# A change to a kernel

A Trainium2 kernel in raw Bass. Each change is traced through the code before it is run; then its result is given, and at the end why.

## The inputs

The reference program's inputs, by name, type and shape:

~~~text
L0_attn_x: float32 [8, 256, 128]
L0_attn_Wqkv: float32 [128, 384]
L0_attn_bqkv: float32 [384]
L0_attn_Wout: float32 [128, 128]
L0_attn_bout: float32 [128]
L0_attn_omega: float32 [2, 16, 8, 32]
L0_attn_quad_nodes: float32 [2]
L0_attn_quad_weights: float32 [2]
L0_ffn_wqkv: float32 [2, 128, 1536]
L0_ffn_q_scale: float32 [2, 64]
L0_ffn_k_scale: float32 [2, 64]
L0_ffn_wo: float32 [2, 512, 128]
L0_ffn_ln_g: float32 [2, 128]
L0_ffn_ln_b: float32 [2, 128]
L0_ffn_w1: float32 [2, 128, 682]
L0_ffn_b1: float32 [2, 682]
L0_ffn_w2: float32 [2, 341, 128]
L0_ffn_b2: float32 [2, 128]
~~~

## The kernel

This version passes the check below. Parts that the changes do not touch are left out, as marked.

~~~python
from contextlib import ExitStack
import concourse.bass as bass
import numpy as np
from concourse import mybir
P = 128
F32 = mybir.dt.float32
BF16 = mybir.dt.bfloat16
ALU = mybir.AluOpType
ACT = mybir.ActivationFunctionType
AXX = mybir.AxisListType.X
BATCH, SEQ, CH = 8, 256, 128
TILES = BATCH * SEQ // P
UPS = SEQ // P
DEPTH = 2
A_HEADS, A_DIM, A_M, A_R = 16, 8, 32, 2
A_FEAT = A_R * A_M
PAIRS = A_HEADS // 2
QUAD = 32
GROUPS = A_HEADS // (P // QUAD)
HALF = P // 2
CLIP = 20.0
HEADS, DIM, WIN = 8, 64, 64
INNER = HEADS * DIM
HP = HEADS // 2
QK_SCALE = -8.0
KEYS = 2 * WIN
VCOL = DIM + 1
MASKED = 1e30
HID = CH * 4 * 2 // 3
HCH = -(-HID // P)
HLAST = HID - (HCH - 1) * P
EPS = 1e-5
def shape_constants():
# ... lines 34 to 38 left out
    power = (t - SEQ // 2) / np.float32(WIN // 2)
# ... lines 40 to 52 left out
    masks = np.stack([np.stack([first[:, swap], mask], 1), np.stack([mask[:, swap], mask], 1)], 1)
    masks = np.concatenate([masks, masks])
    s = np.arange(P)
    causal = (s[:, None] <= s[None, :]).astype(np.float32)
    owner = (s[:, None] // A_DIM == np.arange(A_HEADS)[None, :]).astype(np.float32)
# ... lines 58 to 63 left out
def build(nc, x, Wqkv, bqkv, Wout, bout, omega, nodes, weights, wqkv, q_scale, k_scale, wo, ln_g, ln_b,
          w1, b1, w2, b2, c_rot_cos, c_rot_sin, c_masks, c_ident, c_causal, c_owner, c_node, out):
    with ExitStack() as ctx:
        def sb(name, shape, dt=F32):
            return ctx.enter_context(nc.sbuf_tensor(name, shape, dt))
        def sem(name):
            return ctx.enter_context(nc.semaphore(name))
        x1 = sb("x1", [P, TILES, CH])
        xc = sb("xc", [P, TILES, CH])
        ident = sb("ident", [P, P])
        ident_bf = sb("ident_bf", [P, P], BF16)
        causal = sb("causal", [P, P])
        owner = sb("owner", [P, A_HEADS])
        node_sel = sb("node_sel", [P, A_R])
        rot_cos = sb("rot_cos", [P, UPS, 2, DIM])
        rot_sin = sb("rot_sin", [P, UPS, 2, DIM])
        masks_f = sb("masks_f", [P, 2, 2, KEYS])
        masks = sb("masks", [P, 2, 2, HP, KEYS], BF16)
        a_wqkv = sb("a_wqkv", [P, 3 * CH])
        a_bqkv = sb("a_bqkv", [P, 3 * CH])
        a_wout = sb("a_wout", [P, CH])
        a_bout = sb("a_bout", [P, CH])
        omega_rows = sb("omega_rows", [P, A_R, A_M])
        omega_pad = sb("omega_pad", [P, A_HEADS, A_FEAT])
        quad = sb("quad", [P, 2, A_R])
        quad_t = sb("quad_t", [P, 8, A_R])
        feat_sel = sb("feat_sel", [P, 2, A_R])
        feat_bias = sb("feat_bias", [P, 2])
        feat_ends = sb("feat_ends", [P, 2])
        power = sb("power", [P, 4])
        x_st6 = sb("x_st6", [P, TILES, 6])
        x_st2 = sb("x_st2", [P, TILES, 2])
        x_rstd = sb("x_rstd", [P, TILES])
        st6 = sb("st6", [P, 3, UPS, 6])
        st2 = sb("st2", [P, 3, UPS, 2])
# ... lines 99 to 104 stand in the diff
        a_sq = sb("a_sq", [P, UPS, 2 * CH])
        a_qkn = sb("a_qkn", [P, UPS, 2 * CH])
        a_qkT = sb("a_qkT", [P, 2, 2, SEQ])
        a_exp = sb("a_exp", [P, 2, 4 * SEQ])
        a_f = sb("a_f", [P, 2, 4 * SEQ])
        a_S = sb("a_S", [P, 2, 4, SEQ + P])
        a_vz = sb("a_vz", [P, 3, UPS, A_HEADS, QUAD])
        a_oT = sb("a_oT", [P, 2, GROUPS, SEQ])
        a_den = sb("a_den", [P, 2, UPS, A_HEADS])
        a_o = sb("a_o", [P, UPS, CH])
        a_oT2 = sb("a_oT2", [P, SEQ])
        a_y = sb("a_y", [P, UPS, CH])
        b_wqkv = sb("b_wqkv", [P, 3 * INNER])
        b_wo = sb("b_wo", [P, HP, CH])
# ... lines 119 to 121 left out
        hT = sb("hT", [P, 2, SEQ + 1])
# ... lines 123 to 129 left out
        b_kT = sb("b_kT", [P, HP, 2 * UPS, WIN])
        b_v = sb("b_v", [P, UPS, HEADS, VCOL])
        b_vb = sb("b_vb", [P, UPS, HEADS, VCOL])
# ... lines 133 to 138 left out
        c_w1 = sb("c_w1", [P, 2, HCH * P])
        c_w2 = sb("c_w2", [P, HCH, CH])
        c_b1 = sb("c_b1", [P, 2, HCH])
        c_b2 = sb("c_b2", [P, CH])
        c_lg = sb("c_lg", [P, 1])
        c_lb = sb("c_lb", [P, 1])
        c_x = sb("c_x", [P, UPS, CH])
        c_hn = sb("c_hn", [P, UPS, CH])
        c_hT = sb("c_hT", [P, SEQ])
        c_st6 = sb("c_st6", [P, UPS, 6])
        c_st2 = sb("c_st2", [P, UPS, 2])
        c_rstd = sb("c_rstd", [P, UPS])
        c_gelu = sb("c_gelu", [P, HCH, SEQ])
        c_act = sb("c_act", [P, HCH, SEQ])
        f_y = sb("f_y", [P, TILES, CH])
        f_st6 = sb("f_st6", [P, TILES, 6])
        f_st2 = sb("f_st2", [P, TILES, 2])
# ... lines 156 to 163 stand in the diff
        out_stored = sem("out_stored")
        a_zeroed = sem("a_zeroed")
        zeroed = sem("zeroed")
        prep_dve = sem("prep_dve")
        root_in = sem("root_in")
        root_ready = sem("root_ready")
        quad_logs_in = sem("quad_logs_in")
        quad_logs = sem("quad_logs")
        feat_bias_ready = sem("feat_bias_ready")
        feat_ends_exp = sem("feat_ends_exp")
        prep_done = sem("prep_done")
        masks_ready = sem("masks_ready")
        x_var = sem("x_var")
        x_rstd_ready = sem("x_rstd_ready")
        a_var = [sem("a_var_out"), sem("a_var_in2")]
        a_rstd = [sem("a_rstd_out"), sem("a_rstd_in2")]
        a_ss_ready = sem("a_ss_ready")
        a_rn_ready = sem("a_rn_ready")
        den_ready = sem("den_ready")
        xn_ready = sem("xn_ready")
# ... lines 184 to 189 stand in the diff
        aqkn_ready = sem("aqkn_ready")
        aqkT_ps = sem("aqkT_ps")
        aqkT_sb = sem("aqkT_sb")
        feat_ps = sem("feat_ps")
        feat_exp = sem("feat_exp")
        feat_clip = sem("feat_clip")
        aS_ps = sem("aS_ps")
        aS_upper = sem("aS_upper")
        aS_diag = sem("aS_diag")
# ... lines 199 to 208 left out
        tables_ready = sem("tables_ready")
# ... lines 210 to 217 left out
        hT_sb = sem("hT_sb")
        q_ps = sem("q_ps")
# ... lines 220 to 251 left out
        gelu_sb = sem("gelu_sb")
        act_ready = sem("act_ready")
        xb_ready = sem("xb_ready")
        w2_ps = sem("w2_ps")
        f_var = sem("f_var")
# ... lines 257 to 268 stand in the diff
        STEPS_B = TILES
        STEPS_C = BATCH
# ... lines 271 to 276 stand in the diff
            return flat(xt(buf, b, u))
# ... lines 278 to 294 stand in the diff
                sp.dma_start(qk_scale[:, l, 0, :], q_scale[l].partition_broadcast(P)).then_inc(const_loaded, 16)
                sp.dma_start(qk_scale[:, l, 1, :], k_scale[l].partition_broadcast(P)).then_inc(const_loaded, 16)
            def attn_weights(l):
                if l:
                    sp.wait_ge(wo_ps, l * STEPS_B)
                sp.dma_start(b_wqkv[:], wqkv[l]).then_inc(attn_w_loaded, 16)
                sp.dma_start(b_wo[:], wo[l].rearrange("(k p) n -> p k n", p=P)).then_inc(attn_w_loaded, 16)
            def ffn_weights(l):
                if l:
                    sp.wait_ge(xc_ready, (l + 1) * STEPS_C)
                    sp.wait_ge(fhnT_sb, l * STEPS_C)
                    sp.wait_ge(gelu_sb, l * STEPS_C)
                    sp.wait_ge(xb_ready, l * STEPS_C)
                else:
                    sp.wait_ge(zeroed, ZEROED)
                for g in range(2):
                    sp.dma_start(c_w1[:, g, 0:HID], w1[l][:, g * HID:(g + 1) * HID]).then_inc(ffn_w_loaded, 16)
                    for c in range(HCH):
                        n = P if c < HCH - 1 else HLAST
                        at = g * HID + c * P
                        sp.dma_start(c_b1[0:n, g, c:c + 1], b1[l][at:at + n].unsqueeze(1)).then_inc(ffn_w_loaded, 16)
                sp.dma_start(c_w2[:, 0:HCH - 1, :],
                             w2[l][0:(HCH - 1) * P].rearrange("(k p) n -> p k n", p=P)).then_inc(ffn_w_loaded, 16)
                sp.dma_start(c_w2[0:HLAST, HCH - 1, :], w2[l][(HCH - 1) * P:HID]).then_inc(ffn_w_loaded, 16)
                sp.dma_start(c_b2[:], b2[l].partition_broadcast(P)).then_inc(ffn_w_loaded, 16)
                sp.dma_start(c_lg[:], ln_g[l].unsqueeze(1)).then_inc(ffn_w_loaded, 16)
                sp.dma_start(c_lb[:], ln_b[l].unsqueeze(1)).then_inc(ffn_w_loaded, 16)
            def values_beside(l, i):
                m, u = l * STEPS_B + i, i % UPS
                sp.wait_ge(v_sb, m + 1)
                if m:
                    sp.wait_ge(vb_sb, 32 * m)
                else:
                    sp.wait_ge(zeroed, B_SET)
                for here, at in ((slice(0, WIN), u), (slice(WIN, P), 1 - u)):
                    sp.dma_start(b_vb[here, u], b_v[here, at]).then_inc(vb_sb, 16)
# ... lines 331 to 337 left out
            for f in range(PARTS):
                here = slice(f * TILES // PARTS, (f + 1) * TILES // PARTS)
                sp.wait_ge(f_ready, f + 1)
                sp.dma_start(ov[:, here, :], f_y[:, here, :]).then_inc(out_stored, 16)
            sp.wait_ge(out_stored, PARTS * 16)
        @block.gpsimd
        def _(pool):
            G = nc.gpsimd
# ... lines 346 to 348 left out
            def inverse_root(out, x):
                shape = list(out.shape)
                G.tensor_tensor(x, x, power[:, 2:3].broadcast_to(shape), ALU.add)
                pool.drain()
                return G.tensor_tensor(out, x, power[:, 0:1].broadcast_to(shape), ALU.pow)
            def copied(out, x, b):
                if isinstance(b, int):
                    return G.tensor_tensor(out, x, power[:, 3:4].unsqueeze(2).broadcast_to(list(out.shape)), ALU.add)
                return G.tensor_copy(out, x)
            def inverse_norm(out, x):
                G.tensor_tensor(out, x, power[:, 0:1].broadcast_to(list(out.shape)), ALU.pow)
                pool.drain()
                return G.tensor_scalar(out, out, 1e12, None, ALU.min)
            def a_rstds(i, g):
                pool.wait_ge(a_var[i], g + 1)
                at = i * (1 + g % 2)
                inverse_root(rstd[:, at], st2[:, at, :, 1]).then_inc(a_rstd[i], 1)
# ... lines 366 to 390 stand in the diff
                    for half in range(2):
                        here = slice(half * DIM // 2, (half + 1) * DIM // 2)
# ... lines 393 to 405 stand in the diff
                    pool.wait_ge(b_ss_ready, m + 1)
                    if m:
                        pool.wait_ge(rot_ready, m)
                    inverse_norm(b_rn[:], b_ss[:]).then_inc(b_rn_ready, 1)
                    pool.drain()
# ... lines 411 to 415 left out
                def stream_out(b):
                    copied(c_x[:], xt(xc, b, 0, UPS), b).then_inc(cx_ready, 1)
                    pool.drain()
                    G.tensor_tensor(xt(xc, b, 0, UPS), c_x[:], c_b2[:].unsqueeze(1).broadcast_to([P, UPS, CH]),
                                    ALU.add).then_inc(xb_ready, 1)
                def rstds(m):
                    pool.wait_ge(c_var, m + 1)
                    inverse_root(c_rstd[:], c_st2[:, :, 1]).then_inc(c_rstd_ready, 1)
# ... lines 424 to 442 left out
            for f in range(PARTS + 1):
                if f < PARTS:
                    here = slice(f * TILES // PARTS, (f + 1) * TILES // PARTS)
                    pool.wait_ge(f_var, f + 1)
                    inverse_root(f_rstd[:, here], f_st2[:, here, 1]).then_inc(f_rstd_ready, 1)
                if f >= 1:
                    here = slice((f - 1) * TILES // PARTS, f * TILES // PARTS)
                    pool.wait_ge(f_normed, f)
                    G.tensor_tensor(f_y[:, here, :], f_y[:, here, :], x1[:, here, :], ALU.add).then_inc(f_ready, 1)
        @block.scalar
        def _(act):
            def copy(dst, src):
                return nc.scalar.activation(dst, src, ACT.Copy)
# ... lines 456 to 458 left out
            nc.scalar.activation(quad_t[:, 1], quad_t[:, 0], ACT.Ln).then_inc(quad_logs, 1)
            def a_squares(b):
                act.wait_ge(aqk_sb, (b + 1) * UPS)
                act.wait_ge(a_ss_ready, b)
                nc.scalar.activation(a_sq[:], a_qk[:, b % 2], ACT.Square).then_inc(asq_sb, 1)
            def a_qkT_out(b):
                act.wait_ge(aqkT_ps, b + 1)
                copy(a_qkT[:, b % 2], bank[0][:].rearrange("p (a t) -> p a t", a=2)).then_inc(aqkT_sb, 1)
            def a_features_exp(t):
# ... lines 468 to 470 left out
                nc.scalar.activation(a_exp[:, t % 2], wide[0][:], ACT.Exp, bias=feat_bias[:, 0:1]).then_inc(feat_exp, 1)
# ... lines 472 to 475 left out
            def a_values_out(b, half):
# ... lines 477 to 479 left out
                copy(a_oT[:, b % 2, 2 * half:2 * half + 2],
                     wide[2][:, 512:1024].rearrange("p (g t) -> p g t", t=SEQ)).then_inc(aoT_sb, 1)
            def a_turned_out(b):
                act.wait_ge(ao2_ps, b + 1)
                copy(a_oT2[:], bank[1][:, 0:SEQ]).then_inc(ao2_sb, 1)
            def a_step(g):
                for j in range(4):
                    t = 4 * g + j
                    if t + 1 < 4 * BATCH:
                        a_features_exp(t + 1)
                    if j == 0 and 0 < g <= BATCH:
                        a_values_out(g - 1, 1)
                    if j == 2 and g < BATCH:
                        a_values_out(g, 0)
                    if t < 4 * BATCH:
# ... lines 495 to 514 stand in the diff
                a_step(g)
            act.wait_ge(zeroed, B_SET)
            for l in range(DEPTH):
                def b_shifted(i):
                    b, u = i // UPS % 2, i % UPS
                    act.wait_ge(hT_ps, l * STEPS_B + i + 1)
                    at = u * P
                    copy(hT[0:64, b, at:at + P], wide[0][0:64, 0:P]).then_inc(hT_sb, 1)
                    copy(hT[64:P, b, at + 1:at + 1 + P], wide[0][64:P, 0:P]).then_inc(hT_sb, 1)
# ... lines 524 to 533 left out
                def b_values(i):
# ... lines 535 to 539 left out
                    copy(b_v[:, i % UPS, :, 0:DIM], each).then_inc(v_sb, 1)
                def b_queries(i):
                    act.wait_ge(qT_ps, l * STEPS_B + i + 1)
                    copy(b_qT[:], wide[2][:, 512:1024].rearrange("p (k t) -> p k t", t=P)).then_inc(qT_sb, 1)
# ... lines 544 to 554 left out
                def b_weights_turned(i, half):
                    act.wait_ge(pT_ps, 2 * (l * STEPS_B + i) + half + 1)
                    where = bank[1][:] if half else wide[0][:, 512:1024]
                    copy(b_pT[:, half * HP:(half + 1) * HP], where.rearrange("p (h t) -> p h t", t=P)).then_inc(pT_sb, 1)
# ... lines 559 to 617 left out
        def _(dve):
            V = nc.vector
            def mult(out, a, b):
                return V.tensor_tensor(out, a, b, ALU.mult)
            def stats(tiles, st6, st2, own=True):
                if own:
                    dve.drain()
                for i, t in enumerate(tiles):
                    V.bn_stats(st6[:, i], t)
                dve.drain()
                for i in range(len(tiles)):
                    last = V.bn_aggr(st2[:, i], st6[:, i])
                return last
            def normalised(out, t, i, st2, rstd):
                return V.tensor_scalar(out, t, st2[:, i, 0:1], rstd[:, i:i + 1], ALU.subtract, ALU.mult)
            def then(ins):
                ins.then_inc(prep_dve, 1)
# ... lines 635 to 658 stand in the diff
                dve.wait_ge(asq_sb, b + 1)
# ... lines 660 to 668 stand in the diff
                    mult(a_qkn[:, u].rearrange("p (h d) -> p h d", d=A_DIM),
                         a_qk[:, b % 2, u].rearrange("p (h d) -> p h d", d=A_DIM),
                         r.broadcast_to([P, 2 * A_HEADS, A_DIM])).then_inc(aqkn_ready, 1)
            def a_features_clip(t):
                dve.wait_ge(feat_exp, t + 1)
                V.tensor_scalar(a_f[:, t % 2], a_exp[:, t % 2], feat_ends[:, 0:1], feat_ends[:, 1:2],
                                ALU.max, ALU.min).then_inc(feat_clip, 1)
            def a_scores_diag(t):
                dve.wait_ge(aS_ps, t + 1)
                mult(a_S[:, t % 2, :, 0:SEQ].rearrange("p i (a t) -> p i a t", t=P),
                     wide[1][:].rearrange("p (i a t) -> p i a t", i=4, t=P),
                     causal[:].unsqueeze(1).unsqueeze(1).broadcast_to([P, 4, 2, P])).then_inc(aS_diag, 1)
            def a_outputs(g):
# ... lines 682 to 687 left out
                V.reciprocal(a_den[:, 1], a_den[:, 0]).then_inc(den_ready, 1)
# ... lines 689 to 695 left out
            def a_projected(g):
                dve.wait_ge(ay_ps, g + 1)
                V.tensor_tensor(a_y[:], bank[1][:, 0:SEQ].rearrange("p (u c) -> p u c", u=UPS),
                                a_bout[:].unsqueeze(1).broadcast_to([P, UPS, CH]), ALU.add).then_inc(ay_sb, 1)
                stats([a_y[:, u] for u in range(UPS)], st6[:, 0], st2[:, 0]).then_inc(a_var[0], 1)
            def a_residual(g):
                dve.wait_ge(a_rstd[0], g + 1)
                for u in range(UPS):
                    normalised(a_y[:, u], a_y[:, u], u, st2[:, 0], rstd[:, 0])
                dve.drain()
                V.tensor_tensor(xt(x1, g, 0, UPS), xt(x1, g, 0, UPS), a_y[:], ALU.add)
                at = 1 + g % 2
                stats([one(x1, g, u) for u in range(UPS)], st6[:, at], st2[:, at]).then_inc(a_var[1], 1)
            def a_input2(g):
                dve.wait_ge(a_rstd[1], g + 1)
                for u in range(UPS):
                    ins = normalised(one(xc, g, u), one(x1, g, u), u, st2[:, 1 + g % 2], rstd[:, 1 + g % 2])
                ins.then_inc(xc_ready, 1)
            def a_step(g):
                for j in range(4):
# ... lines 716 to 727 stand in the diff
                        a_outputs(g - 1)
                    if j == 3 and 3 <= g < BATCH + 3:
                        a_input2(g - 3)
                    if t + 1 < 4 * BATCH:
# ... lines 732 to 779 stand in the diff
                    m, at = l * STEPS_B + i, l * UPS + i % UPS
                    if a == 0 and m:
                        dve.wait_ge(rot_ready, m)
                    here = slice(a * INNER, (a + 1) * INNER)
                    mult(b_ra[:, here].rearrange(heads, d=DIM), wide[1][:, here].rearrange(heads, d=DIM),
                         t_cos[:, at, a].unsqueeze(1).broadcast_to([P, HEADS, DIM])).then_inc(k_rot if a else q_rot, 1)
                def b_sine(i, a):
                    m, at = l * STEPS_B + i, l * UPS + i % UPS
                    if a and m:
                        dve.wait_ge(rot_sum, m)
                    here = slice(a * INNER, (a + 1) * INNER)
                    swapped = wide[1][:, here].rearrange(halves, h=HEADS, b=2)[:, :, ::-1, :]
                    mult(b_rb[:, here].rearrange(halves, h=HEADS, b=2), swapped,
                         t_sin[:, at, a].rearrange("p (b d) -> p b d", b=2).unsqueeze(1).broadcast_to(
                             [P, HEADS, 2, DIM // 2])).then_inc(k_rot if a else q_rot, 1)
                def b_squared_norms(i):
# ... lines 796 to 798 left out
                    V.tensor_reduce(out=b_ss[:], in_=b_sq[:].rearrange(heads, d=DIM),
                                    axis=AXX, op=ALU.add).then_inc(b_ss_ready, 1)
                def b_rotated(i):
# ... lines 802 to 804 left out
                    V.tensor_tensor(b_ra[:], b_ra[:], b_rb[:], ALU.add).then_inc(rot_sum, 1)
                def b_normalised(i):
# ... lines 807 to 811 left out
                    mult(b_qk_rot[:].rearrange(heads, d=DIM), b_ra[:].rearrange(heads, d=DIM),
                         b_rn[:].unsqueeze(2).broadcast_to([P, 2 * HEADS, DIM])).then_inc(rot_ready, 1)
# ... lines 814 to 858 left out
                tiles = [bank[1][:, u * CH:(u + 1) * CH] for u in range(UPS)]
# ... lines 860 to 866 left out
                def c_gated(m):
                    dve.wait_ge(w1_ps, m + 1)
                    dve.wait_ge(gelu_sb, m + 1)
                    for c in range(HCH):
                        V.scalar_tensor_tensor(out=c_act[:, c], in0=wide[0][:, c * SEQ:(c + 1) * SEQ],
                                               scalar=c_b1[:, 0, c:c + 1], in1=c_gelu[:, c],
                                               op0=ALU.add, op1=ALU.mult).then_inc(act_ready, 1)
                def c_added(m, b):
                    dve.wait_ge(xb_ready, m + 1)
                    V.tensor_tensor(xt(xc, b, 0, UPS), xt(xc, b, 0, UPS),
                                    wide[2][:, 0:SEQ].rearrange("p (u c) -> p u c", u=UPS),
                                    ALU.add).then_inc(xc_ready, 1)
# ... lines 879 to 899 left out
            dve.wait_ge(xc_ready, (DEPTH + 1) * STEPS_C)
            for f in range(PARTS + 1):
                if f < PARTS:
                    here = slice(f * TILES // PARTS, (f + 1) * TILES // PARTS)
                    stats([xc[:, i] for i in range(here.start, here.stop)], f_st6[:, here], f_st2[:, here],
                          own=False).then_inc(f_var, 1)
                if f >= 1:
                    dve.wait_ge(f_rstd_ready, f)
                    for i in range((f - 1) * TILES // PARTS, f * TILES // PARTS):
                        ins = normalised(f_y[:, i], xc[:, i], i, f_st2, f_rstd)
                    ins.then_inc(f_normed, 1)
# ... lines 911 to 924 stand in the diff
                for a in range(2):
                    for u in range(UPS):
                        last = T.transpose(bank[0][:, a * SEQ + u * P:a * SEQ + (u + 1) * P],
                                           a_qkn[:, u, a * CH:(a + 1) * CH], ident[:])
                last.then_inc(aqkT_ps, 1)
            def a_features(t):
                b, j = t // 4, t % 4
                if j == 0:
                    pe.wait_ge(aqkT_sb, b + 1)
                if t:
                    pe.wait_ge(feat_exp, t)
                for r in range(2):
                    rows, p = slice(r * HALF, (r + 1) * HALF), j + 4 * r
                    last = T.matmul(wide[0][:, r * 512:(r + 1) * 512],
                                    omega_pad[rows, 2 * p:2 * p + 2, :].rearrange("p a f -> p (a f)"),
                                    a_qkT[rows, b % 2].rearrange("p a t -> p (a t)"), start=True, stop=True)
                last.then_inc(feat_ps, 1)
            def a_scores(t):
                pe.wait_ge(feat_clip, t + 1)
# ... lines 944 to 949 stand in the diff
                    if keys == queries:
                        at = hh * 512 + r * SEQ + (1 - keys) * P
                        where = wide[1][:, at:at + P]
                    else:
                        at = hh * SEQ + r * P
                        where = wide[2][:, at:at + P]
                    return T.matmul(where, f[rows, r, 1, keys * P:(keys + 1) * P],
# ... lines 957 to 959 left out
                for n, (first, second) in enumerate(zip(off + diag, diag + off)):
# ... lines 961 to 967 left out
            def a_values(t):
# ... lines 969 to 971 left out
                if j == 0:
                    pe.wait_ge(av_sb, (b + 1) * UPS)
                if j % 2 == 0:
                    pe.wait_ge(aoT_sb, 2 * b + j // 2)
                at = 512 + j % 2 * SEQ
                for keys in range(UPS):
                    for i in range(4):
                        hh, r = i // 2, i % 2
                        weights = a_S[:, t % 2, i, 0:P] if keys else a_S[:, t % 2, i, P:P + SEQ]
# ... lines 981 to 1003 left out
            def a_step(g):
                for j in range(4):
                    t = 4 * g + j
                    if t + 1 < 4 * BATCH:
                        a_features(t + 1)
                    if 0 < t <= 4 * BATCH:
                        a_values(t - 1)
                    if j == 0 and 2 <= g < BATCH + 2:
                        a_out(g - 2)
                    if t < 4 * BATCH:
                        a_scores(t)
                    if j == 0 and g + 2 < BATCH:
# ... lines 1016 to 1022 stand in the diff
                    if j == 2 and 1 <= g <= BATCH:
                        if g + 1 < BATCH:
                            pe.wait_ge(aqkT_sb, g + 2)
                        if g >= 2:
                            pe.wait_ge(ay_sb, g - 1)
# ... lines 1028 to 1043 stand in the diff
            a_features(0)
            for g in range(BATCH + 2):
                a_step(g)
            pe.wait_ge(masks_ready, 2)
            for l in range(DEPTH):
                def b_input_turned(i):
# ... lines 1050 to 1053 left out
                    T.transpose(wide[0][:, 0:P], xc[:, i], ident[:]).then_inc(hT_ps, 1)
                def b_project(i, a, out):
                    at = i % UPS * P
# ... lines 1057 to 1068 left out
                def b_values(i):
                    if 0 < i < 3:
                        pe.wait_ge(v_sb, l * STEPS_B + i)
                    b_project(i, 2, bank[0][:]).then_inc(v_ps, 1)
                def b_turn(i, a, out):
                    for c in range(HP):
                        at = a * INNER + c * P
# ... lines 1076 to 1093 left out
                def b_scores(i):
# ... lines 1095 to 1098 left out
                    for k in range(HP):
                        for w in range(2):
                            slots = slice(u, u + 2 * UPS - 1, UPS) if w else slice(u, 4 - u, 3 - 2 * u)
                            for r in range(2):
                                rows = slice(r * DIM, (r + 1) * DIM)
                                at = r * 512 + k * KEYS
# ... lines 1105 to 1108 left out
                def b_weights_turned(i, half):
# ... lines 1110 to 1117 left out
                    where = bank[1][:] if half else wide[0][:, 512:1024]
# ... lines 1119 to 1121 left out
                def b_weighted(i, r):
# ... lines 1123 to 1126 left out
                    for k in range(HP):
                        h = 2 * k + r
                        at = h // 4 * 512 + h % 4 * VCOL
# ... lines 1130 to 1181 left out
                def c_back(m):
                    pe.wait_ge(fT_sb, m * 2 + 2)
                    for u in range(UPS):
                        at = u * P
# ... lines 1186 to 1253 left out
~~~

## The check

Each version is built for the chip and then run in the instruction-level simulator with its race detector on. The run must end, and the outputs must be finite and agree with the reference within bounds. A version can fail by a data race, a semaphore race, a deadlock, NaN or inf, wrong values, a read of memory that it has not written, or a refusal by the build. The simulator fills memory that was never written with NaN and refuses most reads of bytes that still belong to an earlier tile.

## Change 1, to the kernel above

~~~diff
--- before.py
+++ after.py
@@ -99,6 +99,7 @@
         rstd = sb("rstd", [P, 3, UPS])
         a_ss = sb("a_ss", [P, 2, UPS * 2 * A_HEADS])
         a_rn = sb("a_rn", [P, 2, UPS * 2 * A_HEADS])
+        a_root = sb("a_root", [P, 4, UPS * 2 * A_HEADS])
         xn = sb("xn", [P, TILES, CH])
         xnT_all = sb("xnT_all", [P, TILES, P])
         a_qk = sb("a_qk", [P, 2, UPS, 2 * CH])
@@ -156,8 +157,12 @@
         f_rstd = sb("f_rstd", [P, TILES])
         wide = [ctx.enter_context(nc.psum_tensor(f"wide{i}", [P, 1024], F32)) for i in range(3)]
         bank = [ctx.enter_context(nc.psum_tensor(f"bank{i}", [P, 512], F32)) for i in range(2)]
-        first_loaded = sem("first_loaded")
-        x_loaded = sem("x_loaded")
+        x_loaded = [sem(f"x_loaded{i}") for i in range(4)]
+        quad_loaded = sem("quad_loaded")
+        ident_loaded = sem("ident_loaded")
+        qkv_w_loaded = sem("qkv_w_loaded")
+        qkv_b_loaded = sem("qkv_b_loaded")
+        feat_loaded = sem("feat_loaded")
         const_loaded = sem("const_loaded")
         attn_w_loaded = sem("attn_w_loaded")
         ffn_w_loaded = sem("ffn_w_loaded")
@@ -184,6 +189,7 @@
         aqkv_ps = sem("aqkv_ps")
         aqk_sb = sem("aqk_sb")
         av_sb = sem("av_sb")
+        root_sb = sem("root_sb")
         xnT_all_ps = sem("xnT_all_ps")
         xnT_all_sb = sem("xnT_all_sb")
         asq_sb = sem("asq_sb")
@@ -257,12 +263,12 @@
         f_rstd_ready = sem("f_rstd_ready")
         f_normed = sem("f_normed")
         f_ready = sem("f_ready")
-        FIRST_LOADS = 6
-        X_LOADS = 2
-        CONST_LOADS = 10 + 2 * DEPTH
+        FEAT_LOADS = A_R + 2
+        CONST_LOADS = 6 + 2 * DEPTH
         ATTN_LOADS = 2
         FFN_LOADS = 13
-        TABLE_OPS = 3 * UPS * DEPTH
+        TABLE_OPS = 3 * UPS
+        FRONT = 4
         ZEROED = 5
         B_SET = ZEROED + 2
         PARTS = 4
@@ -271,6 +277,8 @@
         block = ctx.enter_context(nc.Block())
         def xt(buf, b, u=0, n=1):
             return buf[:, bass.ds(b * UPS + u, n), :]
+        def turn_at(g):
+            return 2 if g < 2 else 1
         def flat(t):
             return t.rearrange("p a c -> p (a c)")
         def one(buf, b, u):
@@ -278,17 +286,23 @@
         @block.sync
         def _(sp):
             xv = x.rearrange("b (u p) c -> p (b u) c", p=P)
-            for dst, src in ((x1[:, 0:UPS, :], xv[:, 0:UPS, :]), (quad[:, 0, :], nodes.partition_broadcast(P)),
-                             (quad[:, 1, :], weights.partition_broadcast(P)), (ident[:], c_ident),
-                             (a_wqkv[:], Wqkv), (a_bqkv[:], bqkv.partition_broadcast(P))):
-                sp.dma_start(dst, src).then_inc(first_loaded, 16)
+            def x_load(i, lo, hi):
+                sp.dma_start(x1[:, lo:hi, :], xv[:, lo:hi, :]).then_inc(x_loaded[i], 16)
+            x_load(0, 0, UPS)
+            x_load(1, UPS, 2 * UPS)
+            sp.dma_start(quad[:, 0, :], nodes.partition_broadcast(P)).then_inc(quad_loaded, 16)
+            sp.dma_start(quad[:, 1, :], weights.partition_broadcast(P)).then_inc(quad_loaded, 16)
+            sp.dma_start(ident[:], c_ident).then_inc(ident_loaded, 16)
+            sp.dma_start(a_wqkv[:], Wqkv).then_inc(qkv_w_loaded, 16)
             for r in range(A_R):
-                sp.dma_start(omega_rows[:, r, :], omega[r].rearrange("h d m -> (h d) m")).then_inc(const_loaded, 16)
-            for dst, src in ((owner, c_owner), (node_sel, c_node), (causal, c_causal), (masks_f, c_masks)):
-                sp.dma_start(dst[:], src).then_inc(const_loaded, 16)
-            for lo, hi in ((UPS, TILES // 2), (TILES // 2, TILES)):
-                sp.dma_start(x1[:, lo:hi, :], xv[:, lo:hi, :]).then_inc(x_loaded, 16)
-            for dst, src in ((rot_cos, c_rot_cos), (rot_sin, c_rot_sin), (a_wout, Wout)):
+                sp.dma_start(omega_rows[:, r, :], omega[r].rearrange("h d m -> (h d) m")).then_inc(feat_loaded, 16)
+            for dst, src in ((owner, c_owner), (node_sel, c_node)):
+                sp.dma_start(dst[:], src).then_inc(feat_loaded, 16)
+            x_load(2, 2 * UPS, 4 * UPS)
+            sp.dma_start(a_bqkv[:], bqkv.partition_broadcast(P)).then_inc(qkv_b_loaded, 16)
+            x_load(3, 4 * UPS, TILES)
+            for dst, src in ((causal, c_causal), (masks_f, c_masks), (rot_cos, c_rot_cos), (rot_sin, c_rot_sin),
+                             (a_wout, Wout)):
                 sp.dma_start(dst[:], src).then_inc(const_loaded, 16)
             sp.dma_start(a_bout[:], bout.partition_broadcast(P)).then_inc(const_loaded, 16)
             for l in range(DEPTH):
@@ -366,25 +380,11 @@
             def a_head_norms(b):
                 pool.wait_ge(a_ss_ready, b + 1)
                 inverse_norm(a_rn[:, b % 2], a_ss[:, b % 2]).then_inc(a_rn_ready, 1)
-            def x_rstds(i, tiles):
-                pool.wait_ge(x_var, i + 1)
-                inverse_root(x_rstd[:, tiles], x_st2[:, tiles, 1]).then_inc(x_rstd_ready, 1)
-            pool.wait_ge(root_in, 1)
-            G.tensor_tensor(quad_t[:, 4], quad_t[:, 3], power[:, 1:2].broadcast_to([P, A_R]),
-                            ALU.pow).then_inc(root_ready, 1)
-            x_rstds(0, slice(0, UPS))
-            G.memset(a_vz[:], 0.0).then_inc(a_zeroed, 1)
-            pool.wait_ge(a_zeroed, 1)
-            G.memset(a_vz[:, :, :, :, A_DIM:A_DIM + 1].rearrange("p b u h c -> p (b u h) c"), 1.0).then_inc(a_zeroed, 1)
-            x_rstds(1, slice(UPS, TILES))
-            a_head_norms(0)
-            a_head_norms(1)
-            for buf in (c_w1, c_w2, c_b1, hT, b_kT):
-                G.memset(buf[:], 0.0).then_inc(zeroed, 1)
-            for buf in (b_v, b_vb):
-                G.memset(buf[:], 1.0).then_inc(zeroed, 1)
-            pool.wait_ge(const_loaded, CONST_LOADS * 16)
-            for l in range(DEPTH):
+            def x_rstds(b):
+                here = slice(b * UPS, (b + 1) * UPS)
+                pool.wait_ge(x_var, b + 1)
+                inverse_root(x_rstd[:, here], x_st2[:, here, 1]).then_inc(x_rstd_ready, 1)
+            def tables(l):
                 for u in range(UPS):
                     at = l * UPS + u
                     G.tensor_tensor(t_cos[:, at], rot_cos[:, u], qk_scale[:, l], ALU.mult).then_inc(tables_ready, 1)
@@ -393,13 +393,33 @@
                         there = slice((1 - half) * DIM // 2, (2 - half) * DIM // 2)
                         G.tensor_tensor(t_sin[:, at, :, here], rot_sin[:, u, :, here],
                                         qk_scale[:, l, :, there], ALU.mult).then_inc(tables_ready, 1)
+            G.memset(a_vz[:], 0.0).then_inc(a_zeroed, 1)
+            pool.wait_ge(a_zeroed, 1)
+            G.memset(a_vz[:, :, :, :, A_DIM:A_DIM + 1].rearrange("p b u h c -> p (b u h) c"), 1.0).then_inc(a_zeroed, 1)
+            x_rstds(0)
+            pool.wait_ge(root_in, 1)
+            G.tensor_tensor(quad_t[:, 4], quad_t[:, 3], power[:, 1:2].broadcast_to([P, A_R]),
+                            ALU.pow).then_inc(root_ready, 1)
+            for b in range(1, FRONT):
+                x_rstds(b)
+            for pad in (c_w1[:, :, HID:HCH * P], c_w2[:, HCH - 1], c_b1[:], hT[:, :, 0:1], b_kT[:, :, 1::UPS, :]):
+                G.memset(pad, 0.0).then_inc(zeroed, 1)
+            for ones in (b_v[:, 1], b_v[:, 0, :, DIM:VCOL]):
+                G.memset(ones, 1.0).then_inc(zeroed, 1)
+            a_head_norms(1)
             for g in range(BATCH + 2):
                 if g >= 2:
                     a_rstds(0, g - 2)
+                if FRONT <= g + 3 < BATCH:
+                    x_rstds(g + 3)
                 if g + 2 < BATCH:
                     a_head_norms(g + 2)
                 if g >= 2:
                     a_rstds(1, g - 2)
+                if g == BATCH - 2:
+                    pool.wait_ge(const_loaded, CONST_LOADS * 16)
+                if BATCH - 2 <= g < BATCH - 2 + DEPTH:
+                    tables(g - (BATCH - 2))
             for l in range(DEPTH):
                 def head_norms(i):
                     m = l * STEPS_B + i
@@ -495,20 +515,26 @@
                         a_scores_off(t)
                     if j == 1 and g + 2 < BATCH:
                         a_squares(g + 2)
-                    if j == 1 and g + 1 < BATCH:
+                    if j == turn_at(g) and g + 1 < BATCH:
                         a_qkT_out(g + 1)
                     if j == 3 and 0 < g <= BATCH:
                         a_turned_out(g - 1)
-            for i, (where, lo, hi) in enumerate(((bank[0], 0, UPS), (wide[0], UPS, UPS + 8), (wide[1], UPS + 8, TILES))):
-                act.wait_ge(xnT_all_ps, i + 1)
-                copy(xnT_all[:, lo:hi], where[:, 0:(hi - lo) * P].rearrange("p (i t) -> p i t", t=P)
-                     ).then_inc(xnT_all_sb, 1)
-                if i == 0:
-                    a_squares(0)
-            a_squares(1)
+                    if j == 3 and g + 3 < BATCH:
+                        x_turned_out(g + 3)
+            def x_turned_out(b):
+                act.wait_ge(xnT_all_ps, b + 1)
+                where = (wide[0][:, 0:SEQ], wide[0][:, 512:512 + SEQ], wide[2][:, 0:SEQ])[b] if b < 3 else bank[0][:, 0:SEQ]
+                copy(xt(xnT_all, b, 0, UPS), where.rearrange("p (i t) -> p i t", t=P)).then_inc(xnT_all_sb, 1)
+            x_turned_out(0)
+            x_turned_out(1)
+            x_turned_out(2)
+            a_squares(0)
+            act.wait_ge(a_ss_ready, 1)
+            nc.scalar.activation(a_root[:, 0], a_ss[:, 0], ACT.Sqrt).then_inc(root_sb, 1)
             act.wait_ge(feat_bias_ready, 1)
             nc.scalar.activation(feat_ends[:], quad_t[:, 7], ACT.Exp).then_inc(feat_ends_exp, 1)
             a_qkT_out(0)
+            a_squares(1)
             act.wait_ge(prep_done, 1)
             a_features_exp(0)
             for g in range(BATCH + 1):
@@ -635,24 +661,31 @@
                 prep_count[0] += 1
                 dve.wait_ge(prep_dve, prep_count[0])
             prep_count = [0]
-            dve.wait_ge(first_loaded, FIRST_LOADS * 16)
             x_tiles = [x1[:, i] for i in range(TILES)]
-            stats(x_tiles[0:UPS], x_st6, x_st2, own=False).then_inc(x_var, 1)
+            def x_stats(b):
+                here = slice(b * UPS, (b + 1) * UPS)
+                stats(x_tiles[here], x_st6[:, here], x_st2[:, here], own=False).then_inc(x_var, 1)
+            dve.wait_ge(x_loaded[0], 16)
+            x_stats(0)
+            dve.wait_ge(quad_loaded, 2 * 16)
             V.tensor_scalar(quad_t[:, 0], quad[:, 1], 1.0 / A_M, 2.0 ** -63, ALU.mult, ALU.max).then_inc(quad_logs_in, 1)
             then(V.tensor_scalar(quad_t[:, 2], quad[:, 1], 0.0, None, ALU.is_gt))
             V.tensor_scalar(quad_t[:, 3], quad[:, 0], 0.0, 2.0, ALU.max, ALU.mult).then_inc(root_in, 1)
-            def x_normalised(i):
-                return normalised(xn[:, i], x1[:, i], i, x_st2, x_rstd)
+            def x_normalised(b):
+                dve.wait_ge(x_rstd_ready, b + 1)
+                for i in range(b * UPS, (b + 1) * UPS):
+                    normalised(xn[:, i], x1[:, i], i, x_st2, x_rstd).then_inc(xn_ready, 1)
             def a_biased(b):
                 dve.wait_ge(aqkv_ps, b + 1)
+                where = [wide[1][:, 0:512], wide[1][:, 512:1024]] if b == 1 else [bank[0][:], bank[1][:]]
                 for u in range(UPS):
-                    V.tensor_tensor(a_qk[:, b % 2, u], bank[u][:, 0:2 * CH], a_bqkv[:, 0:2 * CH],
+                    V.tensor_tensor(a_qk[:, b % 2, u], where[u][:, 0:2 * CH], a_bqkv[:, 0:2 * CH],
                                     ALU.add).then_inc(aqk_sb, 1)
                 if b >= 3:
                     dve.wait_ge(av_done, 2 * (b - 2))
                 for u in range(UPS):
                     V.tensor_tensor(a_vz[:, b % 3, u, :, 0:A_DIM],
-                                    bank[u][:, 2 * CH:3 * CH].rearrange("p (h d) -> p h d", d=A_DIM),
+                                    where[u][:, 2 * CH:3 * CH].rearrange("p (h d) -> p h d", d=A_DIM),
                                     a_bqkv[:, 2 * CH:3 * CH].rearrange("p (h d) -> p h d", d=A_DIM),
                                     ALU.add).then_inc(av_sb, 1)
             def a_squared_norms(b):
@@ -660,9 +693,9 @@
                 V.tensor_reduce(out=a_ss[:, b % 2], in_=a_sq[:].rearrange("p u (h d) -> p (u h) d", d=A_DIM),
                                 axis=AXX, op=ALU.add).then_inc(a_ss_ready, 1)
             def a_normalised(b):
-                dve.wait_ge(a_rn_ready, b + 1)
                 dve.wait_ge(aqk_sb, (b + 1) * UPS)
                 if b >= 1:
+                    dve.wait_ge(a_rn_ready, b)
                     dve.wait_ge(aqkT_ps, b)
                 for u in range(UPS):
                     r = a_rn[:, b % 2, u * 2 * A_HEADS:(u + 1) * 2 * A_HEADS].unsqueeze(2)
@@ -716,12 +749,18 @@
                     t = 4 * g + j
                     if j == 0 and 2 <= g < BATCH + 2:
                         a_projected(g - 2)
-                    if j == 1 and g + 1 < BATCH:
+                    if j == 0 and FRONT <= g + 3 < BATCH:
+                        x_stats(g + 3)
+                    if j == 1 and j == turn_at(g) and g + 1 < BATCH:
                         a_normalised(g + 1)
                     if j == 1 and g + 2 < BATCH:
                         a_biased(g + 2)
                     if j == 2 and g + 2 < BATCH:
                         a_squared_norms(g + 2)
+                    if j == 2 and g + 3 < BATCH:
+                        x_normalised(g + 3)
+                    if j == 1 and g == BATCH:
+                        masks_set()
                     if j == 2 and 2 <= g < BATCH + 2:
                         a_residual(g - 2)
                     if j == 3 and 1 <= g <= BATCH:
@@ -732,48 +771,65 @@
                         a_features_clip(t + 1)
                     if t < 4 * BATCH:
                         a_scores_diag(t)
-            dve.wait_ge(x_rstd_ready, 1)
-            for i in range(UPS):
-                x_normalised(i).then_inc(xn_ready, 1)
-            dve.wait_ge(x_loaded, X_LOADS * 16)
-            stats(x_tiles[UPS:], x_st6[:, UPS:], x_st2[:, UPS:], own=False).then_inc(x_var, 1)
-            dve.wait_ge(a_zeroed, 2)
-            a_biased(0)
-            a_squared_norms(0)
-            dve.wait_ge(x_rstd_ready, 2)
-            for i in range(UPS, TILES):
-                x_normalised(i).then_inc(xn_ready, 1)
-            a_biased(1)
-            a_squared_norms(1)
-            dve.wait_ge(const_loaded, CONST_LOADS * 16)
-            V.tensor_copy(masks[:].rearrange("p a b k j -> p (a b) k j"),
-                          masks_f[:].rearrange("p a b j -> p (a b) j").unsqueeze(2).broadcast_to([P, 4, HP, KEYS])
-                          ).then_inc(masks_ready, 1)
-            V.tensor_copy(ident_bf[:], ident[:]).then_inc(masks_ready, 1)
+                    if j == 2 and j == turn_at(g) and g + 1 < BATCH:
+                        a_normalised(g + 1)
+            def masks_set():
+                V.tensor_copy(masks[:].rearrange("p a b k j -> p (a b) k j"),
+                              masks_f[:].rearrange("p a b j -> p (a b) j").unsqueeze(2).broadcast_to([P, 4, HP, KEYS])
+                              ).then_inc(masks_ready, 1)
+                V.tensor_copy(ident_bf[:], ident[:]).then_inc(masks_ready, 1)
+            def a_norms_inverted():
+                dve.wait_ge(root_sb, 1)
+                n, y, r, ss = a_root[:, 1], a_root[:, 2], a_root[:, 3], a_ss[:, 0]
+                then(V.tensor_scalar(n, a_root[:, 0], 1e-12, None, ALU.max))
+                then(V.reciprocal(y, n))
+                then(mult(r, ss, y))
+                then(V.scalar_tensor_tensor(out=n, in0=r, scalar=-0.5, in1=y, op0=ALU.mult, op1=ALU.mult))
+                then(V.scalar_tensor_tensor(out=r, in0=n, scalar=1.5, in1=y, op0=ALU.add, op1=ALU.mult))
+                then(V.tensor_scalar(a_rn[:, 0], r, 1e12, None, ALU.min))
+            dve.wait_ge(x_loaded[1], 16)
+            x_stats(1)
+            x_normalised(0)
+            x_normalised(1)
+            dve.wait_ge(x_loaded[2], 16)
+            x_stats(2)
+            dve.wait_ge(feat_loaded, FEAT_LOADS * 16)
             dve.wait_ge(root_ready, 1)
             then(mult(omega_rows[:], omega_rows[:], quad_t[:, 4].unsqueeze(2).broadcast_to([P, A_R, A_M])))
-            then(mult(omega_pad[:],
-                           omega_rows[:].rearrange("p r m -> p (r m)").unsqueeze(1).broadcast_to([P, A_HEADS, A_FEAT]),
-                           owner[:].unsqueeze(2).broadcast_to([P, A_HEADS, A_FEAT])))
+            mult(omega_pad[:],
+                 omega_rows[:].rearrange("p r m -> p (r m)").unsqueeze(1).broadcast_to([P, A_HEADS, A_FEAT]),
+                 owner[:].unsqueeze(2).broadcast_to([P, A_HEADS, A_FEAT]))
+            x_normalised(2)
             dve.wait_ge(quad_logs, 1)
             then(V.tensor_scalar(quad_t[:, 1], quad_t[:, 1], 0.5, None, ALU.mult))
             then(V.tensor_tensor(quad_t[:, 5], quad_t[:, 1], quad[:, 0], ALU.subtract))
             then(mult(feat_sel[:, 0], quad_t[:, 5], node_sel[:]))
             then(mult(feat_sel[:, 1], quad_t[:, 1], node_sel[:]))
             then(V.tensor_reduce(out=feat_bias[:], in_=feat_sel[:], axis=AXX, op=ALU.add))
-            then(V.tensor_scalar(quad_t[:, 7, 0:1], feat_bias[:, 1:2], -CLIP, None, ALU.add))
-            V.tensor_scalar(quad_t[:, 7, 1:2], feat_bias[:, 1:2], CLIP, None, ALU.add).then_inc(feat_bias_ready, 1)
+            V.tensor_scalar(quad_t[:, 7, 0:1], feat_bias[:, 1:2], -CLIP, None, ALU.add)
+            then(V.tensor_scalar(quad_t[:, 7, 1:2], feat_bias[:, 1:2], CLIP, None, ALU.add))
+            V.tensor_copy(quad_t[:, 5], quad_t[:, 4]).then_inc(feat_bias_ready, 1)
+            dve.wait_ge(a_zeroed, 2)
+            dve.wait_ge(qkv_b_loaded, 16)
+            a_biased(0)
             then(mult(feat_sel[:, 0], quad_t[:, 2], node_sel[:]))
             then(V.tensor_reduce(out=feat_sel[:, 1, 0:1], in_=feat_sel[:, 0], axis=AXX, op=ALU.add))
+            a_squared_norms(0)
+            x_stats(3)
+            a_norms_inverted()
+            a_normalised(0)
             dve.wait_ge(feat_ends_exp, 1)
             then(mult(feat_ends[:], feat_ends[:], feat_sel[:, 1, 0:1].broadcast_to([P, 2])))
             V.tensor_copy(quad_t[:, 5], quad_t[:, 4]).then_inc(prep_done, 1)
-            a_normalised(0)
+            a_biased(1)
+            a_squared_norms(1)
+            dve.wait_ge(x_loaded[3], 16)
+            dve.wait_ge(const_loaded, CONST_LOADS * 16)
             a_features_clip(0)
             for g in range(BATCH + 3):
                 a_step(g)
-            dve.wait_ge(tables_ready, TABLE_OPS)
             for l in range(DEPTH):
+                dve.wait_ge(tables_ready, (l + 1) * TABLE_OPS)
                 heads = "p (h d) -> p h d"
                 halves = "p (h b d) -> p h b d"
                 def b_cosine(i, a):
@@ -911,14 +967,16 @@
         @block.tensor
         def _(pe):
             T = nc.tensor
-            def x_turned(tiles, where, at):
-                for i in tiles:
-                    pe.wait_ge(xn_ready, i + 1)
-                    last = T.transpose(where[:, (i - at) * P:(i - at + 1) * P], xn[:, i], ident[:])
-                return last
+            def x_turned(b, where):
+                for u in range(UPS):
+                    pe.wait_ge(xn_ready, b * UPS + u + 1)
+                    last = T.transpose(where[:, u * P:(u + 1) * P], xn[:, b * UPS + u], ident[:])
+                last.then_inc(xnT_all_ps, 1)
             def a_qkv(b):
+                pe.wait_ge(xnT_all_sb, b + 1)
+                where = [wide[1][:, 0:512], wide[1][:, 512:1024]] if b == 1 else [bank[0][:], bank[1][:]]
                 for u in range(UPS):
-                    last = T.matmul(bank[u][:, 0:3 * CH], xnT_all[:, b * UPS + u], a_wqkv[:], start=True, stop=True)
+                    last = T.matmul(where[u][:, 0:3 * CH], xnT_all[:, b * UPS + u], a_wqkv[:], start=True, stop=True)
                 last.then_inc(aqkv_ps, 1)
             def a_qk_turned(b):
                 pe.wait_ge(aqkn_ready, (b + 1) * UPS)
@@ -944,6 +1002,8 @@
                 if t:
                     pe.wait_ge(aS_diag, t)
                     pe.wait_ge(aS_off, t)
+                else:
+                    pe.wait_ge(av_sb, 2 * UPS)
                 f = a_f[:, t % 2].rearrange("p (r a t) -> p r a t", r=2, a=2)
                 def block(hh, r, keys, queries):
                     rows = slice(hh * HALF, (hh + 1) * HALF)
@@ -1016,7 +1076,7 @@
                         if g >= 2:
                             pe.wait_ge(ay_sb, g - 1)
                         a_qkv(g + 2)
-                    if j == 1 and g + 1 < BATCH:
+                    if j == turn_at(g) and g + 1 < BATCH:
                         if g + 2 < BATCH:
                             pe.wait_ge(av_sb, (g + 3) * UPS)
                         a_qk_turned(g + 1)
@@ -1028,16 +1088,18 @@
                         a_turned_back(g - 1)
                     if j == 3 and 1 <= g <= BATCH:
                         a_out_turned(g - 1)
-            pe.wait_ge(first_loaded, FIRST_LOADS * 16)
-            x_turned(range(UPS), bank[0], 0).then_inc(xnT_all_ps, 1)
-            pe.wait_ge(xnT_all_sb, 1)
+                    if j == 3 and g + 3 < BATCH:
+                        if g == 0:
+                            pe.wait_ge(aqkT_sb, 2)
+                        x_turned(g + 3, bank[0])
+            pe.wait_ge(ident_loaded, 16)
+            pe.wait_ge(qkv_w_loaded, 16)
+            x_turned(0, wide[0][:, 0:512])
             a_qkv(0)
-            x_turned(range(UPS, UPS + 8), wide[0], UPS).then_inc(xnT_all_ps, 1)
-            x_turned(range(UPS + 8, TILES), wide[1], UPS + 8).then_inc(xnT_all_ps, 1)
+            x_turned(1, wide[0][:, 512:1024])
+            x_turned(2, wide[2][:, 0:512])
+            a_qkv(1)
             pe.wait_ge(av_sb, UPS)
-            pe.wait_ge(xnT_all_sb, 2)
-            a_qkv(1)
-            pe.wait_ge(av_sb, 2 * UPS)
             a_qk_turned(0)
             pe.wait_ge(prep_done, 1)
             pe.wait_ge(xnT_all_sb, 3)
~~~

### Trace

1. Hunks in order.
 - New SBUF `a_root` [P,4,64] fp32. `x_loaded` becomes four semaphores; `quad_loaded`, `ident_loaded`, `qkv_w_loaded`, `qkv_b_loaded`, `feat_loaded`, `root_sb` are new.
 - Constants: `FEAT_LOADS`, `CONST_LOADS`, `TABLE_OPS`, `FRONT`; helper `turn_at`.
 - SP: the loads are reordered and split.
 - Pool: per-batch `x_rstds(b)`, smaller memsets, `a_head_norms(0)` gone, `tables(l)` at g=6,7.
 - ACT: `x_turned_out(b)`, a Sqrt into `a_root`, `a_squares(1)` after `a_qkT_out(0)`.
 - DVE: per-batch stats and normalising, `a_norms_inverted`, `masks_set` at g=8, batch 1 biased from `wide[1]`.
 - PE: `x_turned(b, where)`, `a_qkv(1)` into `wide[1]`, a wait for t=0 scores, turns at j=2 for g<2.

2. Load counts. FEAT: two omega rows, `owner`, `node_sel` = 4 = A_R+2. CONST: five in the loop, `a_bout`, 2*DEPTH scales = 6+2*DEPTH. `quad_loaded` is met only at 32, the full sum of its two DMAs. The Trainium skill's DMA page says only the full increment means landed, and each wait here takes the full total.

3. Does any x statistic read an unloaded tile? Load 0 is tiles 0-1, load 1 is 2-3, load 2 is 4-7, load 3 is 8-15. `x_stats(3)` reads tiles 6-7 and runs before the `x_loaded[3]` wait, but `x_loaded[2]` covers it. `x_stats(4)` comes at g=1, after `x_loaded[3]`. DVE reads `ident` in `masks_set`; PE waited for `ident_loaded` before the `aqkv_ps` increments that DVE met. PE's use of `a_wout` follows `aS_diag`, itself after DVE's `const_loaded`.

4. Preamble, can it lock?
 - Pool: a_vz memsets, `x_rstds(0)` on x_var 1, root on root_in, `x_rstds(1..3)`.
 - DVE: stats 0, quad work with root_in, stats 1, normalise 0 (x_rstd_ready 1) and 1 (2), stats 2, root_ready, normalise 2 (3). Each precedes what Pool awaits.
 - PE turns 0, needs xnT_all_sb 1 for `a_qkv(0)`, turns 1 and 2, `a_qkv(1)` on xnT_all_sb 2. ACT copies out 0, 1, 2, then squares 0 on aqk_sb 2.
 - DVE biases 0, reduces 0 (a_ss_ready 1), stats 3 (x_var 4, freeing Pool), waits root_sb 1. ACT needs only a_ss_ready 1 for it.
 - Normalise 0 lets PE turn q/k 0, ACT takes feat_bias_ready (already given), copies out, then squares 1 on aqk_sb 4. DVE biases 1 on aqkv_ps 2, issued by PE before its av_sb wait. No cycle.

5. `a_norms_inverted`: n=max(sqrt,1e-12), y=1/n, r=ss*y, n=-0.5*r*y, r=(n+1.5)*y: one Newton step. Every step is followed by a `prep_dve` wait, so no stale read and no overwrite of a live operand. With ss=0, y=1e12 and r=1.5e12, clipped to 1e12; finite.

6. Are the norm counts off by one? Pool now starts with batch 1, giving a_rn_ready 1; `a_normalised(b)` waits for b. Batch 2 at g=0 gives 2, batch 7 gives 7: they agree. Overwrite of `a_rn[:,0]` by batch 2 needs a_ss_ready 3, which DVE raises after `a_normalised(0)`. Batch 3 overwrites `a_rn[:,1]` after a_ss_ready 4 (g=1, j=2), while `a_normalised(1)` ran at g=0, j=2. `a_ss[:,0]` is rewritten at g=0, j=2, after root_sb. `a_ss[:,1]` is rewritten at g=1, j=2, after a_rn_ready 1 was met. `a_biased(3)` rewrites `a_qk[:,1]` at g=1, j=1, also after normalise 1.

7. Preamble PSUM. `wide[0]` banks hold turns 0 and 1; `a_features(0)` comes after xnT_all_sb 3. `wide[2]` first bank holds turn 2, read out before the same wait. `wide[1]` holds qkv 1; `a_scores(0)` waits `av_sb` 4, DVE's last read of it. `a_qk_turned(0)` overwrites `bank[0]` after av_sb 2. Concurrent accesses lie in different banks.

8. Loop, `bank[0]`.
 - g=0: `a_qkv(2)` at j=0 follows aqkT_sb 1. Turn at j=2 waits av_sb 6. Then `x_turned(3)` at j=3 waits aqkT_sb 2.
 - g=1: `a_qkv(3)` waits xnT_all_sb 4, which is ACT's read of `x_turned(3)`. Turn at j=2 waits av_sb 8, and the j=2 block waits aqkT_sb 3. ACT supplies that in its own j=2, needing aqkn_ready 6 from DVE's end of j=2. DVE first needs exp 7 and scores 6; PE issues the features behind the first and the scores themselves before the turn. No lock.
 - `x_turned(4)` follows `a_out_turned(0)`. If `a_turned_back` uses `bank[0]`, DVE's `a_outputs` read must be finished; the wait inside `a_out_turned` is left out, but it transposes both halves of `a_o`.
 - Middle, g=4: turn at j=1, `x_turned(7)` at j=3, ACT's copy at j=3, `a_qkv(7)` at g=5. Last: g=5 has no further turn of x.

9. Loop on Pool: `x_rstds(4)` at g=1 needs x_var 5, raised at DVE g=1, j=0; DVE meets x_rstd_ready 5 at j=2. At g=2 Pool takes a_var 1, then x_var 6, both from j=0, then a_ss_ready 5 from j=2; DVE's j=2 waits want only the earlier ones. `x_normalised(b)` at g=b-3 precedes the residual of x1[b] at g=b+2.

10. Do the reduced memsets leave bytes unwritten? HID=341, HCH=3, HLAST=85.
 - `c_w1` columns 341-383 are zeroed, 0-340 loaded. `c_w2` last chunk is zeroed on all partitions, the others fully loaded. `c_b1` is whole.
 - `hT`: upper rows are written from column 1, column 0 zeroed; lower rows cover 0-255. The projection read is left out, and `at` reaches 128, so 128 columns end at 255.
 - `b_kT`: score slots at u=0 are (0,3) and (0,2); at u=1 (1,2) and (1,3). Only slot 3 precedes its write, and `1::UPS` zeroes 1 and 3.
 - `b_vb` is fully filled for slot u by two DMAs; its first reads `b_v[64:,1]`, memset to ones. `b_v[:,0]` keeps its ones column.
 - Counts remain 5 and 7, matching ZEROED and B_SET.

11. Tables: three increments per u, 6 per layer, at g=6 and 7; DVE waits 6, then 12. `masks_set` runs at g=8, j=1, inside BATCH+3, and PE waits masks_ready 2. The `quad_t[:,5]` copy overwrites a value whose reader was already waited for. `omega_pad` has no increment of its own, but DVE is strict FIFO and prep_done is later. `a_root` adds 1 KiB per partition.

12. No fault follows from the printed lines. The riskiest new access is `x_turned(g + 3, bank[0])`; its ordering rests on aqkT_sb at g+2, on the partly unseen `a_out_turned`, and on xnT_all_sb before the next `a_qkv`. The forecast is a pass.

Verdict before the run: it passes the check (chance of passing: 84 in 100).

### Result

The version passed the check. It also gave the right result on a Trainium2 chip.

## Why change 1 passed

A near version failed with a data race:

~~~text
PsumBankConflict: PSUM bank conflict (core 0): DVE READ(wide1) and the earlier PE WRITE(wide1) both use PSUM bank 2, partitions 0-31, and nothing orders them: the earlier instruction is PE instruction #866 and engine DVE is only synchronized with PE instructions through #864.
Prior Instruction I-5445 :  PE Matmult wait:S[hT_sb]>=2 out=[dt.float32@wide1_set:[[1024, 128], [1, 512]]] in=[dt.float32@b_wqkv_set:[[1536, 128], [1, 512]], dt.float32@hT_set:[[514, 128], [1, 128]]] start_tensor_calc=True stop_tensor_calc=True tile_size=(128, 128) tile_position=(0, 0)  update:S[q_ps]++1
[cut]
~~~

From that version to this one:

~~~diff
--- before.py
+++ after.py
@@ -831,8 +831,4 @@
             for l in range(DEPTH):
                 dve.wait_ge(tables_ready, (l + 1) * TABLE_OPS)
-            for g in range(BATCH + 3):
-                a_step(g)
-            dve.wait_ge(tables_ready, TABLE_OPS)
-            for l in range(DEPTH):
                 heads = "p (h d) -> p h d"
                 halves = "p (h b d) -> p h b d"
~~~

In the passing version DVE runs `for g in range(BATCH + 3):` with `a_step(g)` once, before `for l in range(DEPTH):`. Each of its waits asks for an absolute count, such as `dve.wait_ge(aS_ps, t + 1)`, which rises to 32 over the 32 values of t. These waits order DVE only against attention work that the other engines do once.

The near version keeps a second `a_step` loop. It stands after a short `for l in range(DEPTH):` whose only body line is `dve.wait_ge(tables_ready, (l + 1) * TABLE_OPS)`, and before the real layer loop, so all of `a_step` is replayed once. On that replay the attention counts are already reached, so the waits hold nothing back. PE has moved on. The message names its `Matmult` with `wait:S[hT_sb]>=2`, writing `wide1` and raising `q_ps`, against a DVE read of `wide1` that is synchronised only through #864 while the writer is #866. The DVE instruction is not named. It is likely the multiply in `a_scores_diag`, the read of `wide[1]` that `a_step` makes.

Removing the replay removes the conflict. The code gives the stale counts and the message gives the pair. The rule is the PSUM page's: two engines on one bank and quadrant must be ordered.

A similar place among the change's other edits is `x_turned(g + 3, bank[0])`. At g = 0, `pe.wait_ge(aqkT_sb, 2)` holds it until ACT has read the bank.

The trace in hindsight. The forecast was right. Steps 7 and 8 decided it: `av_sb` 4 guards the first scores in `wide[1]`, and `aqkT_sb` 2 and 3 guard `bank[0]`. In step 8, "exp 7 and scores 6" holds as tile indices; the semaphore values are `feat_exp` 8 and `aS_ps` 7.

The trace did not examine the handover of `wide[1]` from `a_step` to the layer loop, where the near version broke. Step 11 counted only the table waits and `masks_ready` there.

Step 8 rested on left-out lines of `a_out_turned`, and step 10 on the unseen projection read of `hT`. The run settles both for the simulator's check, and the chip gave the right result.

To carry over. When a change moves a loop or a wait around a layer loop, check that each block using absolute semaphore counts still runs once, because a replay meets every wait at once and can touch a PSUM bank that PE has begun to reuse.
